# A change to a kernel

A Trainium2 kernel in raw Bass. Each change is traced through the code before it is run; then its result is given, and at the end why.

## The inputs

From the reference program:

~~~python
kernel_name = 'mk_decoder_preln_d2_seqx_r4_3afa53'
~~~

The reference program's inputs, by name, type and shape:

~~~text
x: float32 [8, 512, 256]
ctx_1024: float32 [8, 512, 256]
mask_Bx1x1xS2_if1: int32 [8, 1, 1, 512]
L0_attn_weight_qkv: float32 [256, 768]
L0_attn_out_w: float32 [256, 256]
L0_attn_out_b: float32 [256]
L0_xattn_Wq: float32 [256, 16]
L0_xattn_bq: float32 [16]
L0_xattn_Wout: float32 [256, 256]
L0_xattn_bout: float32 [256]
L0_ffn_Wg: float32 [256, 32]
L0_ffn_W1: float32 [32, 256, 128]
L0_ffn_W2: float32 [32, 128, 256]
L0_ffn_W3: float32 [32, 256, 128]
L0_ffn_Ws1: float32 [256, 256]
L0_ffn_Ws2: float32 [256, 256]
L0_ffn_Ws3: float32 [256, 256]
L1_attn_A: float32 [256]
L1_attn_BC: float32 [256, 256]
L1_xattn_Wv: float32 [16, 16]
L1_xattn_Wk: float32 [16, 16]
L1_xattn_Wq: float32 [16, 16]
L1_xattn_Wo: float32 [256, 256]
L1_xattn_bo: float32 [256]
L1_ffn_wg: float32 [64, 256]
L1_ffn_shared_w1: float32 [1536, 256]
L1_ffn_shared_w2: float32 [256, 768]
L1_ffn_expert_w1: float32 [64, 1536, 256]
L1_ffn_expert_w2: float32 [64, 256, 768]
~~~

## The kernel

This version passes the check below. Parts that the changes do not touch are left out, as marked.

~~~python
from contextlib import ExitStack
import numpy as np
import concourse.bass as bass
from concourse import mybir
from concourse.alu_op_type import AluOpType as ALU
F32 = mybir.dt.float32
F16 = mybir.dt.float16
BF16 = mybir.dt.bfloat16
I32 = mybir.dt.int32
U32 = mybir.dt.uint32
ACT = mybir.ActivationFunctionType
AX = mybir.AxisListType
P = 128
B, S, D = 8, 512, 256
NT = B * S // P
TB = S // P
DC = D // P
PLACES = 160
TURNS = B // 2
EPS = 1e-5
class Kit:
    def __init__(self, nc, ctx, prefix):
        self.nc, self.ctx, self.prefix, self.sems = nc, ctx, prefix, []
    def sb(self, name, shape, dtype=F32):
        return self.ctx.enter_context(self.nc.sbuf_tensor(self.prefix + name, shape, dtype))
    def ps(self, name, shape, dtype=F32):
        return self.ctx.enter_context(self.nc.psum_tensor(self.prefix + name, shape, dtype))
    def sem(self, name):
        self.sems.append(self.ctx.enter_context(self.nc.semaphore(self.prefix + name)))
        return self.sems[-1]
# ... lines 31 to 36 left out
class Chain:
    def __init__(self, eng, sem):
        self.eng, self.sem, self.base, self.n = eng, sem, 0, 0
    def turn(self, base):
        self.base, self.n = base, 0
# ... lines 42 to 44 left out
    def wait(self):
        self.eng.wait_ge(self.sem, self.base + self.n)
# ... lines 47 to 62 left out
def norm_stats(nc, ctx, name, x, stats, mean, rstd, fresh=False, loaded=None):
    with ExitStack() as own:
# ... lines 65 to 70 left out
        with nc.Block() as block:
            @block.vector
            def _(dve):
                if not fresh:
                    parts = loaded or [None]
# ... lines 76 to 98 left out
def mix_attention(nc, ctx, x, ident, ident_bf, stats, mean, rstd, w_qkv, out_wT, out_b, meanwhile):
    with ExitStack() as own:
# ... lines 101 to 114 left out
        prob = k.sb("prob", [P, 2, TB, S])
# ... lines 116 to 300 left out
def mix_correlation(nc, ctx, x, ident, stats, mean, rstd, ctx_in, w_q, b_q, w_out, b_out, h_dram, c_dram):
    with ExitStack() as own:
        k = Kit(nc, own, "xa_")
        s = Kit(nc, own, "xa_")
        DH = 16
        TOP = int(2 * np.log(S))
# ... lines 307 to 351 left out
        with nc.Block() as block:
# ... lines 353 to 434 left out
            def _(act):
                act.sem_inc(tp_free, 4)
                with act.Fori(0, TURNS) as i:
                    for sl in range(2):
                        b = i * 2 + sl
                        act.wait_ge(batch_done, b + 1)
                        for c in range(4):
                            act.wait_ge(tp_full, b * 4 + c + 1)
                            dst = (xT if c < 2 else cT)[:, sl, c % 2, :]
                            nc.scalar.activation(dst, tp[:, c, :], ACT.Copy).then_inc(tp_free, 1)
# ... lines 445 to 447 left out
            def _(dve):
# ... lines 449 to 453 left out
                chain.wait()
                with dve.Fori(0, TURNS) as i:
                    for sl in range(2):
                        b = i * 2 + sl
                        dve.wait_ge(batch_done, b + 1)
                        for j in range(TB):
                            t = b * TB + j
                            nc.vector.tensor_scalar(xn[:, sl, j, :], x[:, t, :], mean[:, bass.ds(t, 1)], rstd[:, bass.ds(t, 1)],
                                                    ALU.subtract, ALU.mult).then_inc(xn_ready, 1)
# ... lines 463 to 514 left out
        self.b, self.slot, self.static = b, slot, isinstance(b, int)
        self.first, self.last = self.static and b == 0, self.static and b == B - 1
        self.combines = not self.static or b + 2 < B
        self.gathers = not self.static or b + 3 < B
# ... lines 519 to 525 left out
def mix_heads(nc, ctx, x, ident, ident_bf, stats, mean, rstd, ctx_in, mask_in, w_vT, w_kT, w_qT, w_oT, b_o, part_rows, mask_dram,
              outputs, gathered, place, decay_in, w_bc):
    with ExitStack() as own:
        k = Kit(nc, own, "hd_")
        s = Kit(nc, own, "hd_")
        H, DH = 16, 16
        GH = 4
        NG = H // GH
        Q_PARTS, K_PARTS = (0, 0, 0, 1, 1, 2), (0, 1, 2, 0, 1, 0)
        NPAIR = len(Q_PARTS)
        MASK_ROW = NPAIR * DH
        FIRST_ROWS, ROWS = MASK_ROW + 1, MASK_ROW + 4
        MASKED = -1e20
        NUNIT = GH * TB
# ... lines 540 to 549 left out
        parts = k.sb("parts", [P, 2, 3, DC, S], BF16)
        rest = k.sb("rest", [P, 2, DC, S])
        k_stack = k.sb("k_stack", [ROWS, 2, H, S], BF16)
        q_stack = k.sb("q_stack", [ROWS, 2, H, S], BF16)
        zero = k.sb("zero", [P, 1])
# ... lines 555 to 563 left out
        nparts = k.sb("nparts", [P, 2, P // (GH * TB), GH * TB], BF16)
        nrows = k.sb("nrows", [3 * GH * TB, 2, P], BF16)
        prob = k.sb("prob", [P, NUNIT, S])
        ones_bf = prob[0:ROWS - MASK_ROW, 0, :].bitcast(BF16)[:, 0:S]
# ... lines 568 to 573 left out
        wide = k.ps("wide", [P, 2, 2, S])
        slim = k.ps("slim", [P, 3, S])
        pv = k.ps("pv", [P, S])
        zeroed, loaded, blocks_ready, weights_ready = s.sem("zeroed"), s.sem("loaded"), s.sem("blocks_ready"), s.sem("weights_ready")
        ones_ready, ones_loaded = s.sem("ones_ready"), s.sem("ones_loaded")
# ... lines 579 to 581 left out
        part0_ready, rest_ready, part1_ready, part2_ready = s.sem("part0_ready"), s.sem("rest_ready"), s.sem("part1_ready"), s.sem("part2_ready")
        stored, stacked, masked = s.sem("stored"), [s.sem(f"stacked{g}") for g in range(NG)], s.sem("masked")
        mask_ready, mask_stored = s.sem("mask_ready"), s.sem("mask_stored")
        nstep, nparts_ready = s.sem("nstep"), s.sem("nparts_ready")
        nrows_ready, nrows_loaded = s.sem("nrows_ready"), [s.sem("nrows_loaded0"), s.sem("nrows_loaded1")]
        gate_passed = s.sem("gate_passed")
        slim_full, exp_done, turned = s.sem("slim_full"), s.sem("exp_done"), s.sem("turned")
# ... lines 589 to 595 stand in the diff
        LINKS = 7
# ... lines 597 to 613 stand in the diff
            m = (g + 1) * NSTEP + n + LEAD
            return ("energy", m // (NG * NSTEP), m // NSTEP % NG, m % NSTEP)
        def wide_schedule(first, last, combines):
            items = []
            for g in range(NG):
# ... lines 619 to 625 stand in the diff
                        items.append(REC_AT[g, n])
            return [item for item in items if not (last and item[0] != "fin" and item[1] == 1)]
        def wide_of(bt):
            return wide_schedule(bt.first, bt.last, bt.combines)
        PER_WIDE = len(wide_schedule(False, False, True))
        BASES = [len(BEFORE)]
        for n in range(B):
            BASES.append(BASES[-1] + len(wide_of(Batch(n, n % 2))))
# ... lines 634 to 636 left out
        def wide_use(bt, item):
            base = BASES[bt.b] if bt.static else BASES[1] - PER_WIDE + PER_WIDE * bt.b
            return base + wide_place(bt, item)
        def wide_slot(bt, item):
            base = BASES[bt.b] if bt.static else BASES[1] + PER_WIDE * (1 - bt.slot)
            return (base + wide_place(bt, item)) % 2
        def wide_freed(eng, bt, item):
            before = BEFORE[-2:] if bt.first else [(what, off - 1, *more) for what, off, *more in wide_schedule(False, False, True)[-2:]]
            wide_emptied(eng, bt, (before + wide_of(bt))[wide_place(bt, item)])
        def wide_emptied(eng, bt, item):
            b, n = bt.b + item[1], item[-1]
            if item[0] == "energy":
                eng.wait_ge(maxed, (b * NG + item[2]) * NSTEP + n + 1)
# ... lines 650 to 656 stand in the diff
                eng.wait_ge(scanned, b * DC + n + 1)
            elif item[0] == "rout":
                eng.wait_ge(rec_added, b * 2 + n + 1)
            elif n == 0:
                eng.wait_ge(out_turned, b + 1)
            else:
                eng.wait_ge(x_done, b * 2 + n)
        def slim_schedule(first, last):
            items = []
# ... lines 666 to 675 left out
        def slim_use(bt, item):
            return (1 if bt.first else PER_SLIM * bt.b) + slim_schedule(bt.first, bt.last).index(item)
        def slim_slot(bt, item):
            return ((1 if bt.first else 0) + slim_schedule(bt.first, bt.last).index(item)) % 3
# ... lines 680 to 682 left out
        def slim_emptied(eng, bt, item):
# ... lines 684 to 686 left out
            if item[0] == "second":
                eng.wait_ge(exp_done, at * NUNIT + item[3] + 1)
            elif item[0] == "turn":
                eng.wait_ge(turned, at)
            else:
                eng.wait_ge(nrows_ready, at + 2)
        def wait(eng, sem, n):
            if not isinstance(n, int) or n > 0:
                eng.wait_ge(sem, n)
# ... lines 696 to 698 left out
        with nc.Block() as block:
            @block.sync
            def _(sp):
# ... lines 702 to 707 left out
                    sp.dma_start(cx[:], ctx_tok[b]).then_inc(ctx_loaded, 16)
                def mask_row(b):
                    sp.dma_start(k_stack[MASK_ROW:MASK_ROW + 1, b % 2, :, :],
                                 mask_dram[b:b + 1, :].rearrange("p (a s) -> p a s", a=1).to_broadcast([1, H, S]))\
# ... lines 712 to 723 stand in the diff
                sp.wait_ge(zeroed, 1)
                for stack, n in ((k_stack, ROWS - MASK_ROW), (q_stack, 1)):
                    sp.dma_start(stack[MASK_ROW:MASK_ROW + n].rearrange("p a h s -> p (a h) s"),
                                 ones_bf[0:n, :].unsqueeze(1).to_broadcast([n, 2 * H, S])).then_inc(ones_loaded, 16)
                sp.wait_ge(ones_loaded, 32)
                sp.wait_ge(mask_ready, 1)
                sp.dma_start(mask_dram[:, :], mask_bf).then_inc(mask_stored, 16)
                sp.wait_ge(mask_stored, 16)
                for b in range(B):
                    sp.wait_ge(turned_ready, b * 2 + 1)
                    if b < B - 1:
                        load_ctx(b + 1)
                    if b:
# ... lines 737 to 752 stand in the diff
            @block.gpsimd
            def _(pool):
                nc.gpsimd.memset(blocks[:], 1.0).then_inc(blocks_ready, 1)
                pool.wait_ge(blocks_ready, 1)
                nc.gpsimd.affine_select(out=blocks[:], in_=blocks[:], compare_op=ALU.is_ge, fill=0.0, base=0,
                                        pattern=[[-DH, P // DH], [0, DH]], channel_multiplier=1).then_inc(blocks_ready, 1)
# ... lines 759 to 769 stand in the diff
                        wait(pool, gathered[j], (r * TOP + n) * 16)
# ... lines 771 to 776 stand in the diff
                def add_bias(b):
                    pool.wait_ge(xn_ready, b * TB + TB)
                    for j in range(TB):
                        last = nc.gpsimd.tensor_tensor(x[:, b * TB + j, :], x[:, b * TB + j, :], bias[:], ALU.add)
                    last.then_inc(bias_added, 1)
                def split_max(bt, g):
                    m, p = nmax[:, g % 2], nparts[:, g % 2].rearrange("p n (h c) -> p n h c", h=GH)
                    at = (bt.b * NG + g) * 3
                    z = zero[:].unsqueeze(2).to_broadcast([P, GH, TB])
                    pool.wait_ge(maxed, (bt.b * NG + g) * NSTEP + NSTEP)
                    nc.gpsimd.tensor_tensor(p[:, 0], m, z, ALU.add).then_inc(nstep, 1)
                    pool.wait_ge(nstep, at + 1)
                    nc.gpsimd.tensor_tensor(nrest[:], m, p[:, 0], ALU.subtract).then_inc(nstep, 1)
# ... lines 790 to 792 left out
                    nc.gpsimd.tensor_tensor(p[:, 2], nrest[:], p[:, 1], ALU.subtract).then_inc(nparts_ready, 1)
                def max_rows(bt, g):
                    pool.wait_ge(nrows_ready, bt.b * NG + g + 1)
                    nc.gpsimd.tensor_tensor(gate[:], zero[0:1], zero[0:1], ALU.add).then_inc(gate_passed, 1)
                    pool.dma_start(q_stack[MASK_ROW + 1:ROWS, bt.slot, g * GH:(g + 1) * GH, :]
# ... lines 798 to 807 stand in the diff
                split_max(Batch(0, 0), 0)
                max_rows(Batch(0, 0), 0)
                for b in range(B):
                    bt, nxt = Batch(b, b % 2), Batch(b + 1, (b + 1) % 2)
                    for g in range(NG):
                        if g < NG - 1:
                            split_max(bt, g + 1)
                            max_rows(bt, g + 1)
                        elif b < B - 1:
                            split_max(nxt, 0)
# ... lines 818 to 830 stand in the diff
            def _(pe):
                def prep(nxt, n, at):
                    if n == 0:
                        pe.wait_ge(ctx_loaded, nxt.b * 16 + 16)
                    if n == 1:
                        pe.wait_ge(xn_ready, nxt.b * TB + TB)
# ... lines 837 to 842 left out
                    elif n < 4:
                        pe.wait_ge(turned_ready, nxt.b * 2 + n - 2 + 1)
# ... lines 845 to 854 left out
                def first_energies(bt, g, n, j, at):
                    h, qc = g * GH + n // 2, (n % 2) * 2 + j
                    if n == 0 and j == 0:
                        pe.wait_ge(stacked[g], (bt.b + 1) * (NCOPY * 16))
# ... lines 859 to 864 left out
                def second_energies(bt, g, u):
                    kc, h = u // GH, g * GH + u % GH
                    if u == 0:
                        pe.wait_ge(nrows_loaded[g % 2], (bt.b * (NG // 2) + g // 2 + 1) * 16)
# ... lines 869 to 872 left out
                def values(b, slot, g, kc):
                    at = b * NG + g
                    pe.wait_ge(exp_done, at * NUNIT + (kc + 1) * GH)
# ... lines 876 to 884 left out
                def rows(groups, g, at):
                    pe.wait_ge(nparts_ready, groups + 1)
                    nc.tensor.transpose(slim[:, at, 0:P // 2].bitcast(BF16), nparts[:, g % 2].rearrange("p n m -> p (n m)"),
                                        ident_bf[:]).then_inc(slim_full, 1)
                def turn(groups, at):
                    pe.wait_ge(pv_free, groups + 1)
                    for qc in range(TB):
                        last = nc.tensor.transpose(slim[:, at, qc * P:(qc + 1) * P], oT[:, qc * P:(qc + 1) * P], ident[:])
                    last.then_inc(slim_full, 1)
                def finish(b, slot, n, at):
                    if n == 0:
                        pe.wait_ge(turned, b * NG + NG)
# ... lines 897 to 920 left out
                def group(bt, nxt, g):
                    for n in range(NSTEP):
                        item = ahead(g, n)
                        fbt = nxt if item[1] else bt
                        second_energies(bt, g, 2 * n)
                        if fbt is not None:
                            wide_freed(pe, bt, item)
                            first_energies(fbt, item[2], item[3], 0, wide_slot(bt, item))
                        second_energies(bt, g, 2 * n + 1)
# ... lines 930 to 936 stand in the diff
                            item = ("fin", -1, FIN_AT.index((g, n)))
                            wide_freed(pe, bt, item)
                            finish(bt.b - 1, 1 - bt.slot, item[2], wide_slot(bt, item))
                        if (g, n) in REC_AT and bt.combines:
                            item = REC_AT[g, n]
                            wide_freed(pe, bt, item)
                            combine(bt.b + 2, item, wide_slot(bt, item))
                        if n == TURN_AT and not (bt.first and g == 0):
# ... lines 945 to 964 left out
                for at, item in enumerate(BEFORE):
                    if at >= 2:
                        wide_emptied(pe, b0, BEFORE[at - 2])
                    if item[0] == "prep":
                        prep(b0, item[2], at % 2)
                    elif item[0] in ("rtp", "rout"):
                        combine(item[1], item, at % 2)
# ... lines 972 to 978 stand in the diff
                turn(B * NG, SLIM_END % 3)
                tail = wide_schedule(False, True, False)[-2:] + [("fin", 0, 0)]
                for n in range(NFIN):
# ... lines 982 to 984 left out
            def _(act):
                act.sem_inc(pv_free, 1)
                def copy_out(groups):
                    act.wait_ge(pv_done, groups * TB + TB)
                    wait(act, turned, groups - 1)
                    nc.scalar.activation(oT[:], pv[:], ACT.Copy).then_inc(pv_free, 1)
                def prep(nxt, n, uses, at):
                    act.wait_ge(wide_full, uses + 1)
                    if n < 2:
                        if n == 1:
                            act.wait_ge(rec_added, nxt.b * 2 + 2)
                        nc.scalar.activation((cT, xT)[n][:], wide[:, at], ACT.Copy).then_inc(turned_ready, 1)
# ... lines 997 to 1008 stand in the diff
                    nc.scalar.activation(oT2[:], wide[:, at], ACT.Copy).then_inc(out_turned, 1)
                def batch(bt, nxt):
                    for g in range(NG):
                        at = bt.b * NG + g
                        for n in range(NSTEP):
                            for u in (2 * n, 2 * n + 1):
                                item = ("second", 0, g, u)
                                if u % GH == 0:
                                    act.wait_ge(pv_done, at * TB + u // GH + 1)
                                act.wait_ge(slim_full, slim_use(bt, item) + 1)
                                nc.scalar.activation(prob[:, u, :], slim[:, slim_slot(bt, item), :], ACT.Exp, scale=D ** -0.5)\
# ... lines 1020 to 1029 stand in the diff
                                turn_out(bt.b - 1, wide_use(bt, item), wide_slot(bt, item))
                            if (g, n) == THIRD_AT and bt.first:
                                root(4, TB)
                            if (g, n) == ROOT_AT and bt.combines:
                                root(bt.b + 5, 2 * TB if bt.gathers else TB)
# ... lines 1035 to 1053 left out
                copy_out(B * NG)
                turn_out(B - 1, WIDE_END, WIDE_END % 2)
            @block.vector
            def _(dve):
                def normed(bt):
                    for j in range(TB):
# ... lines 1060 to 1065 stand in the diff
                    nc.vector.tensor_tensor(wt[:], wt[:], blocks[:].rearrange("p a e -> p (a e)"), ALU.mult).then_inc(weights_ready, 1)
                nc.vector.tensor_scalar(mask_bf, mask, 0.0, MASKED, ALU.is_equal, ALU.mult).then_inc(mask_ready, 1)
                nc.vector.memset(v[:], 0.0).then_inc(rsum_ready, 1)
# ... lines 1069 to 1077 stand in the diff
                    nc.vector.tensor_reduce(nmax[:, g % 2, n // 2, c:c + 2], wide[:, at], AX.X, ALU.max, negate=True)\
                        .then_inc(maxed, 1)
                def rows(groups, g, earlier, uses, at):
                    dve.wait_ge(slim_full, uses + 1)
                    wait(dve, nrows_loaded[g % 2], earlier * 16)
                    nc.vector.tensor_copy(nrows[:, g % 2, :], slim[0:3 * GH * TB, at, 0:P // 2].bitcast(BF16))\
                        .then_inc(nrows_ready, 1)
                def turn(groups, slot, g, uses, at):
                    m = slim[:, at, :].rearrange("p (c h n) -> p c h n", c=TB, n=2 * DH)
                    dve.wait_ge(slim_full, uses + 1)
                    nc.vector.reciprocal(rsum[:], m[:, :, :, DH]).then_inc(rsum_ready, 1)
                    dve.wait_ge(rsum_ready, groups + 1)
                    out = o[:, slot, :, g * GH * DH:(g + 1) * GH * DH]
                    nc.vector.tensor_tensor(out.rearrange("p c (h e) -> p c h e", e=DH), m[:, :, :, 0:DH],
                                            rsum[:].unsqueeze(3).to_broadcast([P, TB, GH, DH]),
                                            ALU.mult).then_inc(turned, 1)
                def finish(b, n, uses, at):
# ... lines 1095 to 1097 left out
                    xs = x[:, bass.ds(b * TB + 2 * (n - 1), 2), :].rearrange("p j n -> p (j n)")
                    nc.vector.tensor_tensor(xs, xs, wide[:, at, 0, :], ALU.add).then_inc(x_done, 1)
                    dve.wait_ge(x_done, b * 2 + n)
                    for j in range(2):
                        t = b * TB + 2 * (n - 1) + j
                        nc.vector.bn_stats(stats[:, t, :], x[:, t, :]).then_inc(stats_done, 1)
                chain = Chain(dve, chained)
# ... lines 1105 to 1110 stand in the diff
                    dve.sem_inc(passed, 1)
                    sums(r * TB + 2 * pair, 2)
                def mean_of(t, n, count):
                    ts, h, vs = bass.ds(t, n), half_diff[:, 0:n], var[:, 0:n]
# ... lines 1115 to 1117 left out
                    chain.link(nc.vector.tensor_tensor(h, stats[:, ts, 1], stats[:, ts, 4], ALU.subtract))
# ... lines 1119 to 1124 left out
                def root_of(t, n, nth):
                    dve.wait_ge(dev_ready, nth + 1)
                    dve.sem_inc(passed, 1)
                    chain.link(nc.vector.reciprocal(rstd[:, bass.ds(t, n)], dev[:, 0:n]))
                def rec_norm(r, pair):
                    if pair == 0:
                        wait(dve, turned_ready, (r - 1) * 2 + 2)
                    for j in (2 * pair, 2 * pair + 1):
                        t = r * TB + j
                        nc.vector.tensor_scalar(xn[:, j, :], x[:, t, :], mean[:, bass.ds(t, 1)], rstd[:, bass.ds(t, 1)],
                                                ALU.subtract, ALU.mult).then_inc(rec_normed, 1)
                def combine(r, item, uses, at):
# ... lines 1137 to 1141 left out
                    else:
                        xs = x[:, bass.ds(r * TB + 2 * item[2], 2), :].rearrange("p j n -> p (j n)")
                        nc.vector.tensor_tensor(xs, xs, wide[:, at, 0, :], ALU.add).then_inc(rec_added, 1)
                def added_sums(r, pair):
                    dve.wait_ge(rec_added, r * 2 + pair + 1)
                    dve.sem_inc(passed, 1)
                    sums(r * TB + 2 * pair, 2)
                def batch(bt, nxt):
# ... lines 1150 to 1171 stand in the diff
                            if (g, n) == THIRD_AT and bt.first:
                                for pair in range(2):
                                    gathered_sums(2, pair)
                                mean_of(2 * TB, TB, 20)
                                var_of(2 * TB, TB)
                                root_of(2 * TB, TB, 4)
                            if bt.combines:
                                if (g, n) in NORM_AT:
                                    rec_norm(r2, NORM_AT.index((g, n)))
                                if (g, n) in REC_AT:
                                    item = REC_AT[g, n]
                                    combine(r2, item, wide_use(bt, item), wide_slot(bt, item))
                                if (g, n) in ADDED_AT:
# ... lines 1185 to 1208 stand in the diff
                    if item == ("prep", 0, 1):
                        for pair in range(2):
                            added_sums(0, pair)
# ... lines 1212 to 1219 stand in the diff
                    if item == ("energy", 0, 1, 0):
                        for pair in range(2):
                            added_sums(1, pair)
                        norm_all(TB, TB, 16, 3)
                    if item[0] == "energy":
                        maxima(item[2], item[3], at, at % 2)
                    elif item[0] == "prep" and item[2] in (2, 3):
# ... lines 1227 to 1233 stand in the diff
                    finish(B - 1, n, WIDE_END + n, (WIDE_END + n) % 2)
                dve.wait_ge(turned, B * NG)
                dve.wait_ge(stats_done, NT)
        s.clear()
def normed_and_logits(nc, ctx, name, x, ident, mean, rstd, w_gate, n_exp, xnT, logits, rows=None):
    with ExitStack() as own:
# ... lines 1240 to 1249 left out
        lt_full, lt_free, stored = s.sem("lt_full"), s.sem("lt_free"), [s.sem("stored0"), s.sem("stored1")]
        with nc.Block() as block:
            @block.sync
            def _(sp):
                sp.dma_start(wg[:], w_gate.rearrange("(c p) n -> p c n", p=P)).then_inc(loaded, 16)
                if rows is not None:
                    for sem in stored:
                        sp.sem_inc(sem, 16)
                    with sp.Fori(0, TURNS) as i:
                        for sl in range(2):
                            b = i * 2 + sl
                            sp.wait_ge(xn_ready, b * TB + TB)
                            sp.dma_start(rows[bass.ds(b * S, S), 0:D].rearrange("(j p) d -> p j d", p=P), xn[:, sl])\
                                .then_inc(stored[sl], 16)
                    for sem in stored:
# ... lines 1265 to 1297 left out
            def _(act):
                act.sem_inc(tp_free, 2)
                with act.Fori(0, TURNS) as i:
                    for sl in range(2):
                        b = i * 2 + sl
                        act.wait_ge(tp_full, b + 1)
                        nc.scalar.activation(xnT[:, :, bass.ds(b * S, S)], tp[:, sl], ACT.Copy).then_inc(tp_free, 1)
            @block.vector
            def _(dve):
# ... lines 1307 to 1309 left out
                with dve.Fori(0, TURNS) as i:
                    for sl in range(2):
                        b = i * 2 + sl
                        dve.wait_ge(xn_free, b + 1)
                        if rows is not None:
                            dve.wait_ge(stored[sl], i * 16 + 16)
                        for j in range(TB):
                            t = b * TB + j
                            nc.vector.tensor_scalar(xn[:, sl, j, :], x[:, t, :], mean[:, bass.ds(t, 1)], rstd[:, bass.ds(t, 1)],
                                                    ALU.subtract, ALU.mult).then_inc(xn_ready, 1)
# ... lines 1320 to 1331 left out
def softmax_scores(nc, dve, chain, logits, nmax, total, exp_ready, exp_go):
    n = logits.shape[2]
    chain.link(nc.vector.tensor_reduce(nmax[:], logits[:], AX.X, ALU.max))
    nc.vector.tensor_tensor(logits[:], logits[:], nmax[:].unsqueeze(2).to_broadcast([P, NT, n]), ALU.subtract).then_inc(exp_go, 1)
# ... lines 1336 to 1339 left out
def mix_experts_routed(nc, ctx, x, ident, mean, rstd, w_gate, w_in, w_out, places, outputs, scattered, place):
    with ExitStack() as own:
        k = Kit(nc, own, "mr_")
        s = Kit(nc, own, "mr_")
        E, TOP, CAP, F = 32, 4, 2048, 128
# ... lines 1345 to 1367 left out
            before = k2.sb("before", [P, NT, E])
# ... lines 1369 to 1459 left out
        with ExitStack() as own2:
# ... lines 1461 to 1473 left out
            loaded, rows_ready, passed = s.sem("sh_loaded"), s.sem("rows_ready"), s.sem("passed")
# ... lines 1475 to 1477 left out
            with nc.Block() as block:
# ... lines 1479 to 1489 left out
                def _(pool):
                    nc.gpsimd.iota(tile_no[:], pattern=[[1, TILES + 2 * UNROLL]], base=-LAG_Y, channel_multiplier=0,
                                   allow_small_or_imprecise_dtypes=True).then_inc(numbered, 1)
                    with pool.Fori(0, B) as b:
                        for j in range(TB):
                            pool.wait_ge(rows_ready, (b * TB + j) * 3 + 3)
                            pool.sem_inc(passed, 1)
                            for n in range(TOP):
                                nc.gpsimd.indirect_dma_start(out=places[:, :],
                                                             out_offset=bass.IndirectOffsetOnAxis(ap=now[:, j, n:n + 1], axis=0),
# ... lines 1500 to 1700 left out
def mix_experts_sparse(nc, ctx, x, ident, stats, mean, rstd, w_gate, w_exp, sw_in, sw_out, rows, out):
    with ExitStack() as own:
        k = Kit(nc, own, "me_")
        s = Kit(nc, own, "me_")
        E, TOP, CAP, F = 64, 8, PLACES, 768
# ... lines 1706 to 1712 left out
        passed = s.sem("passed")
# ... lines 1714 to 1731 left out
        def gather(pool, e, sl, count):
            take(pool, e, sl, (now_a, now_b), count)
            for dst, index in ((xa, now_a), (xb, now_b)):
                nc.gpsimd.indirect_dma_start(out=dst[:, sl, :], out_offset=None, in_=rows[:, :],
                                             in_offset=bass.IndirectOffsetOnAxis(ap=index[:, sl, :], axis=0))\
                    .then_inc(g_loaded[sl], 16)
        with ExitStack() as own2:
# ... lines 1739 to 1758 left out
            before = k2.sb("before", [P, 1])
            order = k2.sb("order", [P, TH])
            zero = k2.sb("zero", [P, D + E])
# ... lines 1762 to 1765 left out
            place = k2.sb("place", [P, 1])
# ... lines 1767 to 1775 left out
            gates_ready, stored, order_ready, zero_ready = s.sem("gates_ready"), s.sem("stored"), s.sem("order_ready"), s.sem("zero_ready")
# ... lines 1777 to 1788 left out
            with nc.Block() as block:
# ... lines 1790 to 1833 left out
                def _(pe):
# ... lines 1835 to 1839 left out
                    def turn(b):
                        pe.wait_ge(xn_ready, b * TB + TB)
                        for c in range(DC):
                            at = ready(("turn", b, c))
                            for j in range(TB):
                                last = nc.tensor.transpose(ring[:, at, j * P:(j + 1) * P], xn[:, b % 2, j, c * P:(c + 1) * P], ident[:])
                            last.then_inc(ring_full, 1)
# ... lines 1847 to 1926 left out
                def _(dve):
# ... lines 1928 to 1942 left out
                    def normed(b):
                        if b >= 2:
                            dve.wait_ge(ring_full, ITEMS.index(("turn", b - 2, 1)) + 1)
                            dve.wait_ge(rows_stored[b % 2], b // 2 * 16)
                        for j in range(TB):
                            t = b * TB + j
                            nc.vector.tensor_scalar(xn[:, b % 2, j, :], x[:, t, :], mean[:, t:t + 1], rstd[:, t:t + 1],
                                                    ALU.subtract, ALU.mult).then_inc(xn_ready, 1)
# ... lines 1951 to 2061 left out
        with nc.Block() as block:
# ... lines 2063 to 2070 left out
            def _(pool):
                def scatter(e, sl, count, first):
# ... lines 2073 to 2076 left out
                    for src, index in ((oa, then_a), (ob, then_b)):
                        nc.gpsimd.indirect_dma_start(out=out[:, :],
                                                     out_offset=bass.IndirectOffsetOnAxis(ap=index[:, sl, :], axis=0),
# ... lines 2080 to 2180 left out
def program(nc, a, out):
    scratch = {name: nc.dram_tensor(name, shape, dtype).ap() for name, shape, dtype in (
# ... lines 2183 to 2186 left out
    with ExitStack() as ctx:
# ... lines 2188 to 2196 left out
        gathered = [k.sem(f"gathered{j}") for j in range(TB)]
        identity_stage(nc, ctx, ident, ident_bf)
        with ExitStack() as early:
            ROWS = 7
            zero = Kit(nc, early, "z_").sb("zero", [P, ROWS, D + 32])
            zero_ready, cleared = k.sem("zero_ready"), k.sem("cleared")
            places, outputs = scratch["places"], scratch["outputs"]
# ... lines 2204 to 2230 left out
        with ExitStack() as routed:
            TOP = 4
            r = Kit(nc, routed, "rt_")
            place = r.sb("place", [P, NT, TOP], I32)
# ... lines 2235 to 2273 left out
~~~

## The check

Each version is built for the chip and then run in the instruction-level simulator with its race detector on. The run must end, and the outputs must be finite and agree with the reference within bounds. A version can fail by a data race, a semaphore race, a deadlock, NaN or inf, wrong values, a read of memory that it has not written, or a refusal by the build. The simulator fills memory that was never written with NaN and refuses most reads of bytes that still belong to an earlier tile. The race detector takes semaphore waits and drains, with what follows from them, as order. Queue order serves between TensorE's matmuls and transposes, except in the row-tile case below; on another engine it does not order a compute instruction's write after an earlier compute instruction's read, whatever the distance. It also counts as data races, when nothing orders them, two engines on one PSUM bank and 32-partition quadrant, reads included; two matmuls from different row tiles of one tiling mode into one bank and quadrant; and two Pool instructions in which different Q7 cores both read or both write the same 16 partitions, the cores being counted from each operand's start partition. A wait on an engine's compute instruction covers its earlier compute instructions. Most reads of SBUF or PSUM bytes last written under another tensor's name are refused, padding included.

## Change 1, to the kernel above

~~~diff
--- before.py
+++ after.py
@@ -589,7 +589,7 @@
         pv_done, pv_free = s.sem("pv_done"), s.sem("pv_free")
         rsum_ready, out_turned, x_done, stats_done = s.sem("rsum_ready"), s.sem("out_turned"), s.sem("x_done"), s.sem("stats_done")
         rec_stats, var_ready, dev_ready, chained = s.sem("rec_stats"), s.sem("var_ready"), s.sem("dev_ready"), s.sem("chained")
-        passed = s.sem("passed")
+        passed, taken = s.sem("passed"), s.sem("taken")
         rec_normed, scanned, rec_added = s.sem("rec_normed"), s.sem("scanned"), s.sem("rec_added")
         TOP = place.shape[2]
         NPREP, NSTEP, NFIN = 5, GH * TB // 2, 3
@@ -597,17 +597,20 @@
         LEAD = NSTEP // 2
         NCOPY = 2 * NPAIR
         ctx_tok = ctx_in.rearrange("b (j p) d -> b p j d", p=P)
-        PREP_AT = (0, 1, 2, 4, 6)
-        REST_AT, PART1_AT = (3, 5), (4, 6)
+        PREP_AT = {0: 0, 2: 2, 3: 1, 4: 4, 6: 3}
+        REST_AT, PART1_AT = ((0, 3), (0, 7)), ((0, 4), (1, 0))
         FIN_AT = ((1, 1), (1, 4), (2, 1))
         COPY_AT, TURN_AT, ROWS_AT = 2, 4, 5
-        REC_AT = {(1, 3): ("rtp", 2, 0), (1, 5): ("rtp", 2, 1), (1, 7): ("rout", 2, 0), (2, 3): ("rout", 2, 1)}
-        NORM_AT, ADDED_AT = ((1, 0), (1, 2)), ((2, 0), (2, 5))
-        SUMS_AT, CHAIN_AT, ROOT_AT = ((3, 3), (3, 4)), ((3, 5), (3, 6)), (3, 6)
-        THIRD_AT = (0, 6)
+        REC_AT = {(1, 5): ("rtp", 2, 0), (1, 7): ("rtp", 2, 1), (2, 3): ("rout", 2, 0), (2, 5): ("rout", 2, 1)}
+        NORM_AT, ADDED_AT = ((1, 1), (1, 3)), ((2, 6), (2, 7))
+        SUMS_AT, CHAIN_AT, ROOT_AT = ((3, 4), (3, 5)), ((3, 6), (3, 7)), (3, 7)
+        ROOTED_AT, NORMED_AT, THIRD_AT = 1, 2, (0, 6)
         BEFORE = [("prep", 0, n) for n in (0, 2, 4)] + [("rtp", 0, 0), ("rtp", 0, 1), ("rout", 0, 0), ("rout", 0, 1)]\
             + [("prep", 0, n) for n in (1, 3)] + [("energy", 0, 0, n) for n in range(NSTEP)]\
             + [("rtp", 1, 0), ("rtp", 1, 1), ("rout", 1, 0), ("rout", 1, 1)] + [("energy", 0, 1, n) for n in range(LEAD)]
+        def row(r, j, n):
+            at = (1 - r) * NUNIT // 2 + j * TOP // 2 + n // 2
+            return prob[:, at, (n % 2) * D:(n % 2 + 1) * D]
         def head(g, i):
             return g * GH + i
         def ahead(g, n):
@@ -619,7 +622,7 @@
                 for n in range(NSTEP):
                     items.append(ahead(g, n))
                     if g == 0 and n in PREP_AT:
-                        items.append(("prep", 1, PREP_AT.index(n)))
+                        items.append(("prep", 1, PREP_AT[n]))
                     if (g, n) in FIN_AT and not first:
                         items.append(("fin", -1, FIN_AT.index((g, n))))
                     if (g, n) in REC_AT and combines:
@@ -650,7 +653,7 @@
             elif item[0] == "prep" and n < 2:
                 eng.wait_ge(turned_ready, b * 2 + n + 1)
             elif item[0] == "prep" and n < 4:
-                eng.wait_ge(rest_ready, b * 2 + n - 2 + 1)
+                eng.wait_ge(rest_ready, (b * 2 + n - 2) * DC + DC)
             elif item[0] == "prep":
                 eng.wait_ge(v_ready, b + 1)
             elif item[0] == "rtp":
@@ -712,12 +715,18 @@
                         .then_inc(masked, 16)
                 def store_part(a, part):
                     sp.dma_start(part_rows[a, part].rearrange("(c p) s -> p c s", p=P), parts[:, a, part]).then_inc(stored, 16)
-                def stacks(b, g):
+                def part_stored(b, a, part):
+                    if part == 0:
+                        sp.wait_ge(part0_ready, (b * 2 + a) * DC + DC)
+                    else:
+                        sp.wait_ge((part1_ready, part2_ready)[part - 1], b * 2 + a + 1)
+                    store_part(a, part)
+                def stacks(b, g, a, copies):
                     rows = slice(g * GH * DH, (g + 1) * GH * DH)
-                    for a, (stack, which) in enumerate(((k_stack, K_PARTS), (q_stack, Q_PARTS))):
-                        for n, part in enumerate(which):
-                            sp.dma_start(stack[n * DH:(n + 1) * DH, b % 2, g * GH:(g + 1) * GH, :],
-                                         part_rows[a, part, rows, :].rearrange("(h e) s -> e h s", e=DH)).then_inc(stacked[g], 16)
+                    stack, which = ((k_stack, K_PARTS), (q_stack, Q_PARTS))[a]
+                    for n in copies:
+                        sp.dma_start(stack[n * DH:(n + 1) * DH, b % 2, g * GH:(g + 1) * GH, :],
+                                     part_rows[a, which[n], rows, :].rearrange("(h e) s -> e h s", e=DH)).then_inc(stacked[g], 16)
                 load_ctx(0)
                 sp.dma_start(wbc[:], w_bc.rearrange("(c p) n -> p c n", p=P)).then_inc(loaded, 16)
                 sp.dma_start(decay[:], decay_in.rearrange("(c p) -> p c", p=P), allow_slow_non_contiguous=True).then_inc(loaded, 16)
@@ -737,16 +746,21 @@
                         for g in range(NG):
                             sp.wait_ge(stacked[g], 16 * NCOPY * b)
                     mask_row(b)
-                    for a in range(2):
-                        sp.wait_ge(part0_ready, b * 2 + a + 1)
-                        store_part(a, 0)
-                        sp.wait_ge(part1_ready, b * 2 + a + 1)
-                        store_part(a, 1)
-                        sp.wait_ge(part2_ready, b * 2 + a + 1)
-                        store_part(a, 2)
-                    sp.wait_ge(stored, (b + 1) * 6 * 16)
+                    for part in range(3):
+                        part_stored(b, 0, part)
+                    sp.wait_ge(stored, b * 96 + 48)
                     for g in range(NG):
-                        stacks(b, g)
+                        stacks(b, g, 0, range(NPAIR))
+                    for part in range(2):
+                        part_stored(b, 1, part)
+                    sp.wait_ge(stored, b * 96 + 80)
+                    stacks(b, 0, 1, range(NPAIR - 1))
+                    part_stored(b, 1, 2)
+                    for g in range(1, NG):
+                        stacks(b, g, 1, range(NPAIR - 1))
+                    sp.wait_ge(stored, b * 96 + 96)
+                    for g in range(NG):
+                        stacks(b, g, 1, range(NPAIR - 1, NPAIR))
                 for sem in stacked:
                     sp.wait_ge(sem, 16 * NCOPY * B)
                 sp.wait_ge(masked, 16 * B)
@@ -759,11 +773,6 @@
                 pool.wait_ge(blocks_ready, 2)
                 nc.gpsimd.affine_select(out=blocks[:], in_=blocks[:], compare_op=ALU.is_ge, fill=0.0, base=DH - 1,
                                         pattern=[[DH, P // DH], [0, DH]], channel_multiplier=-1).then_inc(blocks_ready, 1)
-                for n, (t, value) in enumerate(((ones_bf, 1.0), (nparts[:], 0.0), (zero[:], 0.0))):
-                    if n:
-                        pool.wait_ge(zeroed, n)
-                    nc.gpsimd.memset(t, value).then_inc(zeroed, 1)
-                pool.wait_ge(zeroed, 3)
                 def gathers(r, first, last):
                     for m in range(first, last):
                         n, j = m // TB, m % TB
@@ -771,6 +780,12 @@
                         nc.gpsimd.indirect_dma_start(out=x[:, r * TB + j, :], out_offset=None, in_=outputs[:, :],
                                                      in_offset=bass.IndirectOffsetOnAxis(ap=place[:, r * TB + j, n:n + 1], axis=0),
                                                      compute_op=ALU.add).then_inc(gathered[j], 16)
+                def gathered_rows(r):
+                    for j in range(TB):
+                        for n in range(TOP):
+                            nc.gpsimd.indirect_dma_start(out=row(r, j, n), out_offset=None, in_=outputs[:, :],
+                                                         in_offset=bass.IndirectOffsetOnAxis(ap=place[:, r * TB + j, n:n + 1], axis=0))\
+                                .then_inc(gathered[j], 16)
                 def third_part(b, a):
                     pool.wait_ge(part1_ready, b * 2 + a + 1)
                     nc.gpsimd.tensor_tensor(parts[:, a, 2], rest[:, a], parts[:, a, 1], ALU.subtract).then_inc(part2_ready, 1)
@@ -798,10 +813,14 @@
                                    .rearrange("a h (c p) -> a (h c) p", p=P),
                                    nrows[:, g % 2, :]).then_inc(nrows_loaded[g % 2], 16)
                 ALL = TB * TOP
-                gathers(0, 0, ALL)
+                gathered_rows(0)
+                pool.wait_ge(zeroed, 3)
+                pool.wait_ge(ones_loaded, 32)
+                pool.wait_ge(mask_stored, 16)
+                pool.sem_inc(passed, 1)
+                gathered_rows(1)
                 pool.wait_ge(loaded, 8 * 16)
                 third_part(0, 0)
-                gathers(1, 0, ALL)
                 third_part(0, 1)
                 add_bias(0)
                 gathers(2, 0, ALL // 2)
@@ -818,13 +837,12 @@
                             max_rows(nxt, 0)
                         if g == 0 and b == 0:
                             gathers(2, ALL // 2, ALL)
-                        if g == 0 and b < B - 1:
-                            third_part(b + 1, 0)
-                            third_part(b + 1, 1)
-                        if g == 1 and b < B - 1:
+                        if g < 2 and b < B - 1:
+                            third_part(b + 1, g)
+                        if g == NG - 1 and b < B - 1:
                             add_bias(b + 1)
                         if bt.gathers and g < NG - 1:
-                            gathers(b + 3, (0, 4, 10)[g], (4, 10, ALL)[g])
+                            gathers(b + 3, (0, 5, 10)[g], (5, 10, ALL)[g])
                 for sem in nrows_loaded:
                     pool.wait_ge(sem, 16 * B * NG // 2)
             @block.tensor
@@ -930,7 +948,7 @@
                         if fbt is not None:
                             first_energies(fbt, item[2], item[3], 1, wide_slot(bt, item))
                         if g == 0 and n in PREP_AT and nxt is not None:
-                            item = ("prep", 1, PREP_AT.index(n))
+                            item = ("prep", 1, PREP_AT[n])
                             wide_freed(pe, bt, item)
                             prep(nxt, item[2], wide_slot(bt, item))
                         if (g, n) in FIN_AT and not bt.first:
@@ -972,7 +990,8 @@
                     else:
                         for j in range(2):
                             first_energies(b0, item[2], item[3], j, at % 2)
-                rows(0, 0, 0)
+                    if item == ("rtp", 1, 1):
+                        rows(0, 0, 0)
                 all_batches(pe, batch)
                 values(B - 1, 1, NG - 1, TB - 1)
                 slim_emptied(pe, LAST, slim_schedule(False, True)[-3])
@@ -997,12 +1016,13 @@
                     elif n < 4:
                         if n == 2:
                             wait(act, stored, nxt.b * (6 * 16))
-                        nc.scalar.activation(parts[:, n - 2, 0], wide[:, at], ACT.Copy).then_inc(part0_ready, 1)
+                        for c in range(DC):
+                            nc.scalar.activation(parts[:, n - 2, 0, c, :], wide[:, at, c, :], ACT.Copy).then_inc(part0_ready, 1)
                     else:
                         nc.scalar.activation(v[:, nxt.slot, :, :, 0:DH].rearrange("p j h e -> p (j h) e"),
                                              wide[:, at].rearrange("p a (m e) -> p (a m) e", e=DH), ACT.Copy).then_inc(v_ready, 1)
                 def second_part(b, a):
-                    act.wait_ge(rest_ready, b * 2 + a + 1)
+                    act.wait_ge(rest_ready, (b * 2 + a) * DC + DC)
                     nc.scalar.activation(parts[:, a, 1], rest[:, a], ACT.Copy).then_inc(part1_ready, 1)
                 def turn_out(b, uses, at):
                     act.wait_ge(wide_full, uses + 1)
@@ -1020,10 +1040,10 @@
                                     .then_inc(exp_done, 1)
                             if n == COPY_AT and not (bt.first and g == 0):
                                 copy_out(at)
-                            if nxt is not None and g == 0 and n in PART1_AT:
-                                second_part(nxt.b, PART1_AT.index(n))
+                            if nxt is not None and (g, n) in PART1_AT:
+                                second_part(nxt.b, PART1_AT.index((g, n)))
                             if nxt is not None and g == 0 and n in PREP_AT:
-                                item = ("prep", 1, PREP_AT.index(n))
+                                item = ("prep", 1, PREP_AT[n])
                                 prep(nxt, item[2], wide_use(bt, item), wide_slot(bt, item))
                             if (g, n) == FIN_AT[0] and not bt.first:
                                 item = ("fin", -1, 0)
@@ -1060,6 +1080,8 @@
                         t = bt.b * TB + j
                         nc.vector.tensor_scalar(xn[:, j, :], x[:, t, :], mean[:, bass.ds(t, 1)], rstd[:, bass.ds(t, 1)],
                                                 ALU.subtract, ALU.mult).then_inc(xn_ready, 1)
+                for t, value in ((ones_bf, 1.0), (nparts[:], 0.0), (zero[:], 0.0)):
+                    nc.vector.memset(t, value).then_inc(zeroed, 1)
                 dve.wait_ge(loaded, 8 * 16)
                 dve.wait_ge(blocks_ready, 3)
                 for wt in (wk, wq, wv):
@@ -1069,9 +1091,11 @@
                 dve.wait_ge(rsum_ready, 1)
                 nc.vector.memset(v[:, :, :, :, DH:DH + 1].rearrange("p a j h n -> p (a j h) n"), 1.0).then_inc(ones_ready, 1)
                 def residue(b, a, uses, at):
-                    dve.wait_ge(part0_ready, b * 2 + a + 1)
                     wait(dve, part2_ready, b * 2)
-                    nc.vector.tensor_tensor(rest[:, a], wide[:, at], parts[:, a, 0], ALU.subtract).then_inc(rest_ready, 1)
+                    for c in range(DC):
+                        dve.wait_ge(part0_ready, (b * 2 + a) * DC + c + 1)
+                        nc.vector.tensor_tensor(rest[:, a, c, :], wide[:, at, c, :], parts[:, a, 0, c, :], ALU.subtract)\
+                            .then_inc(rest_ready, 1)
                 def maxima(g, n, uses, at):
                     dve.wait_ge(wide_full, uses + 1)
                     c = (n % 2) * 2
@@ -1105,6 +1129,18 @@
                 def sums(t, n):
                     for j in range(n):
                         nc.vector.bn_stats(stats[:, t + j, :], x[:, t + j, :]).then_inc(rec_stats, 1)
+                def add_rows(r):
+                    for j in range(TB):
+                        t, at = r * TB + j, (r * TB + j) * TOP
+                        dve.wait_ge(gathered[j], (r + 1) * (16 * TOP))
+                        for n in (0, 2):
+                            nc.vector.tensor_tensor(row(r, j, n), row(r, j, n), row(r, j, n + 1), ALU.add).then_inc(taken, 1)
+                        dve.wait_ge(taken, at + 2)
+                        nc.vector.tensor_tensor(row(r, j, 0), row(r, j, 0), row(r, j, 2), ALU.add).then_inc(taken, 1)
+                        dve.wait_ge(taken, at + 3)
+                        nc.vector.tensor_tensor(x[:, t, :], x[:, t, :], row(r, j, 0), ALU.add).then_inc(taken, 1)
+                        dve.wait_ge(taken, at + 4)
+                        sums(t, 1)
                 def gathered_sums(r, pair):
                     for j in (2 * pair, 2 * pair + 1):
                         dve.wait_ge(gathered[j], (r + 1) * (16 * TOP))
@@ -1150,22 +1186,25 @@
                     if not bt.first:
                         chain.turn(BEFORE_LOOP + (bt.b - 1) * LINKS)
                     r2, r3 = bt.b + 2, bt.b + 3
+                    many = 2 * TB if bt.gathers else TB
                     for g in range(NG):
-                        if g == 0 and nxt is not None:
-                            normed(nxt)
                         for n in range(NSTEP):
+                            if n == TURN_AT and not (bt.first and g == 0):
+                                item = ("turn", 0, g)
+                                turn(bt.b * NG + g, bt.slot if g else 1 - bt.slot, (g - 1) % NG, slim_use(bt, item), slim_slot(bt, item))
                             item = ahead(g, n)
                             if not (bt.last and item[1]):
                                 maxima(item[2], item[3], wide_use(bt, item), wide_slot(bt, item))
-                            if g == 0 and n in REST_AT and nxt is not None:
-                                item = ("prep", 1, REST_AT.index(n) + 2)
-                                residue(nxt.b, REST_AT.index(n), wide_use(bt, item), wide_slot(bt, item))
-                            if n == TURN_AT and not (bt.first and g == 0):
-                                item = ("turn", 0, g)
-                                turn(bt.b * NG + g, bt.slot if g else 1 - bt.slot, (g - 1) % NG, slim_use(bt, item), slim_slot(bt, item))
                             if n == ROWS_AT and not (bt.last and g == NG - 1):
                                 item = ("rows", 0, g)
                                 rows(bt.b * NG + g + 1, (g + 1) % NG, bt.b * (NG // 2) + (g + 1) // 2, slim_use(bt, item), slim_slot(bt, item))
+                            if g == 0 and n == ROOTED_AT and not bt.first and (not bt.static or bt.b + 1 < B):
+                                root_of((bt.b + 1) * TB, 2 * TB if bt.combines else TB, bt.b + 4)
+                            if g == 0 and n == NORMED_AT and nxt is not None:
+                                normed(nxt)
+                            if (g, n) in REST_AT and nxt is not None:
+                                item = ("prep", 1, REST_AT.index((g, n)) + 2)
+                                residue(nxt.b, REST_AT.index((g, n)), wide_use(bt, item), wide_slot(bt, item))
                             if (g, n) in FIN_AT[1:] and not bt.first:
                                 item = ("fin", -1, FIN_AT.index((g, n)))
                                 finish(bt.b - 1, item[2], wide_use(bt, item), wide_slot(bt, item))
@@ -1185,24 +1224,20 @@
                                     added_sums(r2, ADDED_AT.index((g, n)))
                                 if (g, n) in SUMS_AT and bt.gathers:
                                     gathered_sums(r3, SUMS_AT.index((g, n)))
-                                many = 2 * TB if bt.gathers else TB
                                 if (g, n) == CHAIN_AT[0]:
                                     mean_of(r2 * TB, many, bt.b * 8 + 28 if bt.gathers else 8 * B)
                                 if (g, n) == CHAIN_AT[1]:
                                     var_of(r2 * TB, many)
-                                if (g, n) == (NG - 1, NSTEP - 1):
-                                    root_of(r2 * TB, many, bt.b + 5)
                     if bt.first:
                         assert chain.n == BEFORE_LOOP
                 def norm_all(t, n, count, nth):
                     mean_of(t, n, count)
                     var_of(t, n)
                     root_of(t, n, nth)
-                BEFORE_LOOP = 6 * LINKS
+                BEFORE_LOOP = 6 * LINKS - 1
                 for at, item in enumerate(BEFORE):
                     if item == ("rtp", 0, 0):
-                        for pair in range(2):
-                            gathered_sums(0, pair)
+                        add_rows(0)
                         norm_all(0, TB, 4, 0)
                         for pair in range(2):
                             rec_norm(0, pair)
@@ -1212,8 +1247,7 @@
                         norm_all(0, TB, 8, 1)
                         normed(Batch(0, 0))
                     if item == ("rtp", 1, 0):
-                        for pair in range(2):
-                            gathered_sums(1, pair)
+                        add_rows(1)
                         norm_all(TB, TB, 12, 2)
                         for pair in range(2):
                             rec_norm(1, pair)
@@ -1227,7 +1261,8 @@
                         residue(0, item[2] - 2, at, at % 2)
                     elif item[0] != "prep":
                         combine(item[1], item, at, at % 2)
-                rows(0, 0, 0, 0, 0)
+                    if item == ("rtp", 1, 1):
+                        rows(0, 0, 0, 0, 0)
                 all_batches(dve, batch)
                 turn(B * NG, 1, NG - 1, SLIM_END, SLIM_END % 3)
                 for n in range(1, NFIN):
~~~

### Trace

1. Hunks in order.
 - `taken` semaphore added.
 - Schedule tables re-laid: `PREP_AT` as a dict, `REST_AT`/`PART1_AT` as pairs, REC/NORM/ADDED/SUMS/CHAIN shifted, `row(r, j, n)` views into `prob`.
 - `wide_schedule` and the prep branch of `wide_emptied` follow; `rest_ready` counts per half.
 - SP: `part_stored`, split `stacks`, `stored` thresholds 48/80/96.
 - Pool: memsets removed; `gathered_rows` plain gathers into `prob`, `gathered[j]`; `third_part` and `add_bias` moved; gather split 5/10.
 - PE: `PREP_AT[n]`, early `rows(0, 0, 0)`.
 - ACT: `part0_ready` per half, `second_part` at new places.
 - DVE: memsets, split `residue`, `add_rows`, reordered batch body, deferred `root_of`, `BEFORE_LOOP`.

2. Prep order. Steps 0, 2, 3, 4, 6 run prep 0, 2, 1, 4, 3. Is a wide slot reused before it is drained? Around steps 2 and 3 the items are energy 2, prep 2, energy 3, prep 1, alternating over two slots. Prep 1 takes prep 2's slot and waits `rest_ready` at `(b * 2 + 0) * DC + DC`. DVE does `residue` at (0, 3) after that step's maxima, and PE issued energy 3 before prep 1, so no cycle. Prep 3 at step 6 is followed by energy 7, then (1, 0) takes its slot; DVE's residue at (0, 7) frees it. `turned_ready` still rises for prep 0, then prep 1, matching `n - 2 + 1`.

3. Halves. ACT increments `part0_ready` twice per tensor; residue waits `(b * 2 + a) * DC + c + 1`, so for b=0: 1, 2, 3, 4. SP waits 2 and 4; `second_part` waits `rest_ready` 2 and 4. During the overlap ACT could still be reading the wide bank of half 1 while DVE reads that of half 0: each half is S fp32 = 2048 bytes, a bank of its own, so no shared bank. Closed.

4. SP stores. Three stores, then `stored` 48 for b=0; two more, then 80; one more, then 96. Each threshold is the sum of everything issued so far, and the next store is issued after the wait. No partial sum is mixed. `stacked[g]` receives 6 + 5 + 1 = 12 copies, which is `NCOPY`. The rows read for copy 5 of q (part 2) follow the 96 wait; copies 0 to 4 use parts 0 and 1, covered by 80.

5. Deferred root. Links: four `norm_all` calls and the third-row chain give 5 × 7 = 35, plus six in batch 0 without its root, 41 = `6 * LINKS - 1`. Batch 1 starts at 41 with root, mean, var = 7. `root_of((b+1)*TB, ..., b+4)` in batch 1 waits `dev_ready` 6; the old batch 0 call used nth 5, also 6. Width: `combines` at b is b+2 < B, the same as `gathers` at b-1. In the last batch the guard b+1 < B excludes it. `normed` at step 2 follows the root at step 1. Consistent.

6. Early `rows(0, 0, 0)`. PE and DVE both place it after `("rtp", 1, 1)`. Can it block? It needs `nparts_ready`, from Pool's `split_max(Batch(0, 0), 0)`, needing `maxed` 8, met by the eight energies earlier in `BEFORE`. Pool ahead of that needs `third_part`, `xn_ready` and gathers; each comes from earlier items. No cycle.

7. `prob` reuse. NUNIT = 16, so row set 0 occupies units 8 to 15 and row set 1 units 0 to 7. `ones_bf` lies in unit 0. Row set 1 is issued behind `zeroed` 3, `ones_loaded` 32 and `mask_stored` 16. The place of `mask` and `mask_bf` is in left-out lines 568 to 573. First exps write `prob` after `slim_full` of the second energies, which need `nrows_loaded[0]`, hence DVE's `rows`, issued behind `add_rows(1)`, whose results DVE has waited for via `taken` 32. Ordered.

8. `add_rows` arithmetic. `at` = 0, 4, ..., 12 for r=0 and 16, ..., 28 for r=1; each tile increments `taken` four times, with waits +2, +3, +4. Same-engine dependences are covered. DVE memsets of `ones_bf`, `nparts` and `zero` are legal, and Pool waits `zeroed` 3 before using them.

9. `gathered[j]`. The removed path ran `wait(pool, gathered[j], (r * TOP + n) * 16)` before each gather, so one gather per semaphore was in flight. `gathered_rows(r)` has no wait at all: four gathers per j, each `.then_inc(gathered[j], 16)`. For r=0, `gathered[0]` is due 64 in total. DVE waits `dve.wait_ge(gathered[j], (r + 1) * (16 * TOP))`, i.e. 64. Can anything else raise `gathered[0]` before that? `gathered_rows(1)` targets the same four semaphores.

10. What separates the two calls? Pool's lines are `wait_ge(zeroed, 3)`, `wait_ge(ones_loaded, 32)`, `wait_ge(mask_stored, 16)`, `sem_inc(passed, 1)`. `zeroed` comes from DVE's opening memsets, `ones_loaded` and `mask_stored` from SP stores that depend on `mask_ready`, which DVE raises before any `add_rows`. None follows from a set 0 gather's completion. So up to eight gathers on `gathered[0]` are in flight, reaching 128. The wait for 64 can be met by, say, 63 increments of set 0 and one of set 1.

11. Does the shared Pool queue close this? The Trainium skill's DMA page says a DMA's 16 increments come from engines that finish independently, and that two DMAs in flight on one semaphore let a wait pass before the first has fully landed; it asks for one semaphore per in-flight slot, and says nothing orders DMAs across the 16 engines. An engine ahead of the rest may post for set 1 while another still owes set 0. DVE's add then may read a `prob` row not yet landed. The line of issue gives no completion order.

12. Later uses: r=1 waits 128, and `gathers(2, ...)` first waits `(2 * 4 + 0) * 16` = 128 on Pool, so set 1's wait is clean. Only the set 0 wait is exposed.

13. Weighing: schedule tables, link counts, store thresholds and `prob` ordering hold. The set 0 wait at 64 can be met by set 1's increments on every j; that is a semaphore race, and the unsafe read of `prob` is its consequence. A detector crediting Pool-queue DMAs with in-order completion would let it by, which is the remaining doubt. The forecast is a semaphore race.

Verdict before the run: it fails with a semaphore race (chance of passing: 24 in 100).

### Result

The version failed with a semaphore race.

~~~text
SemaphoreRace: DVE (I-10702) waits for semaphore $108 all_gathered0 >= 64, which can be met by Pool (I-5092) (incremented it to 16), Pool (I-5095) (incremented it to 32), Pool (I-5098) (incremented it to 48), Pool (I-5101) (incremented it to 64) and also by Pool (I-5144) (incremented it to 80), Pool (I-5147) (incremented it to 96), Pool (I-5150) (incremented it to 112), Pool (I-5153) (incremented it to 128): on hardware the wait may pass after either.
~~~

## Trying a fix

Steps 9 to 11 found this fault. DVE's `all_gathered0 >= 64` is the set 0 wait in `add_rows(0)`; the increments to 16 through 64 are set 0's four gathers, those to 80 through 128 set 1's. Set 1 has to be ordered after set 0's completion, for all four `gathered[j]`.

~~~diff
--- before.py
+++ after.py
@@ -818,4 +818,6 @@
                 pool.wait_ge(ones_loaded, 32)
                 pool.wait_ge(mask_stored, 16)
+                for sem in gathered:
+                    pool.wait_ge(sem, TOP * 16)
                 pool.sem_inc(passed, 1)
                 gathered_rows(1)
~~~

Pool now issues `gathered_rows(1)` only after each `gathered[j]` has reached 64, so set 1's increments follow all those that DVE's wait counts. Set 0 needs nothing from DVE, so the waits add no cycle, and no count changes; set 2 already waits for 128. What weighs against it is a second fault behind the first: the place of the mask in `prob` is left out, and the re-laid schedule and early `rows` have not run to the end. Chance of passing: 73 in 100.

The patched version passed the check.

The run confirms that Pool's four waits for 64 remove the race and that nothing behind it fails the check; it was not run on a chip. The patch cures the fault. It gives up the overlap of set 1's gathers with set 0's landing, and orders somewhat more than needed: a wait per `j` inside `gathered_rows` would do. The forecast left the place of the mask in `prob` open, as those lines are left out.

## Why change 1 failed

The deciding rule is in the Trainium skill's DMA page: of two DMAs in flight on one semaphore, the later one's increments can let a wait pass before the earlier has landed. Before the change, `gathers` had `wait(pool, gathered[j], (r * TOP + n) * 16)` before each gather, so none was issued until the earlier ones on its semaphore had landed. A chip would be exposed too: DVE could add a stale `prob` row.

The trace in hindsight. The forecast before the first run was right. Steps 9 to 11 decided it. Step 5's count holds: the link lines are partly left out, but the passing kernel before the change asserted `chain.n == BEFORE_LOOP` with `6 * LINKS` over six chains (four `norm_all` calls, the third-row chain and batch 0's), which makes each 7 links. Step 10 is false on one point: `ones_loaded` does not depend on `mask_ready`, since SP issues those copies after `sp.wait_ge(zeroed, 1)` and before `sp.wait_ge(mask_ready, 1)`; only `mask_stored` does. Its conclusion stands, as neither follows from a gather. Step 7 left the place of `mask` open; the patched version passed, so the check found no fault there. The first result settles step 13's doubt: for this wait the detector gives set 0's and set 1's gathers on one semaphore no completion order.

To carry over. When two batches of DMAs share a semaphore and a consumer waits for the first batch's count, check that the second batch is issued only after that full count has arrived, since the wait can otherwise be met by increments of both.
